# A change to a kernel

A Trainium2 kernel in raw Bass. Each change is traced through the code before it is run; then its result is given, and at the end why.

## The inputs

From the reference program:

~~~python
kernel_name = 'mk_seq_preln_d2_jaxref_r8_6cfa47'
~~~

The reference program's inputs, by name, type and shape:

~~~text
L0_attn_x: float32 [2, 1024, 256]
L0_attn_w_qkv: float32 [768, 256]
L0_attn_w_proj: float32 [256, 256]
L0_attn_b_proj: float32 [256]
L0_ffn_Wg: float32 [2, 256]
L0_ffn_W0a: float32 [512, 256]
L0_ffn_b0a: float32 [512]
L0_ffn_W0b: float32 [256, 512]
L0_ffn_b0b: float32 [256]
L0_ffn_W1a: float32 [512, 256]
L0_ffn_b1a: float32 [512]
L0_ffn_W1b: float32 [256, 512]
L0_ffn_b1b: float32 [256]
L1_attn_Wq: float32 [256, 2048]
L1_attn_bq: float32 [2048]
L1_attn_Wk: float32 [256, 2048]
L1_attn_bk: float32 [2048]
L1_attn_Wv: float32 [256, 2048]
L1_attn_bv: float32 [2048]
L1_attn_Wo: float32 [2048, 256]
L1_attn_bo: float32 [256]
L1_ffn_w1: float32 [1024, 256]
L1_ffn_b1: float32 [1024]
L1_ffn_w2: float32 [256, 1024]
L1_ffn_b2: float32 [256]
~~~

## The kernel

This version passes the check below. Parts that the changes do not touch are left out, as marked.

~~~python
from contextlib import ExitStack
import concourse.bass as bass
from concourse import mybir
from concourse.alu_op_type import AluOpType as ALU
ACT = mybir.ActivationFunctionType
AX = mybir.AxisListType
F32 = mybir.dt.float32
F32R = mybir.dt.float32r
P = 128
B, T, C = 2, 1024, 256
TB = T // P
NT = B * TB
CH = C // P
G = 512
NG = B * T // G
TPG = G // P
EPS_LN = 1e-5
H0, D0 = 8, 32
HPH = P // D0
VW = D0 + 1
NW = P + HPH
EPS_A = 1e-15
H1, D1 = 16, 128
SCALE = float(D1) ** -0.5
QH = 4
QUADS = H1 // QH
KB = B + B * CH
XW = C + 2
F0, F1 = 512, 1024
FT = 4
UNITS = 2 * NG
def hidden(k, g, e):
    return [("H", k, g, e, f) for f in range(FT)]
def outputs(k, g, e):
    return [("Y", k, g, e, q) for q in range(2)]
def weave(main, *extra):
    plan = []
    for n, item in enumerate(main):
        plan.append(item)
        plan += extra[n] if n < len(extra) else []
    return plan
def make_plan():
    plan = [("S", 0, 0), ("W", "qkv"), ("N", 0, 0), ("T", 0, 0), ("S", 0, 1), ("kv", 0), ("N", 0, 1), ("kv", 1), ("vk", 0),
            ("T", 0, 1), ("kv", 2), ("vk", 1), ("kv", 3), ("vk", 2), ("q", 0), ("S", 0, 2), ("kv", 4), ("vk", 3), ("q", 1),
            ("kv", 5), ("vk", 4), ("N", 0, 2), ("q", 2), ("kv", 6), ("vk", 5), ("q", 3), ("kv", 7), ("vk", 6),
            ("T", 0, 2), ("vk", 7), ("S", 0, 3), ("kv", 8), ("bd", 0), ("kv", 9), ("vk", 8), ("N", 0, 3), ("W", "proj")]
    plan += weave([("kv", 10), ("vk", 9), ("kv", 11), ("vk", 10), ("kv", 12), ("vk", 11), ("kv", 13),
                   ("vk", 12), ("kv", 14), ("vk", 13), ("kv", 15), ("vk", 14)],
                  [("nd", 0)], [("T", 0, 3), ("W", "wg"), ("nd", 1)], [("W", "w0a")], [("nd", 2)],
                  [("W", "w0b")], [("nd", 3)], [("OT", 0), ("W", "w1a"), ("nd", 4)], [("pr", 0), ("W", "w1b"), ("nd", 5)],
                  [("pr", 1)], [("S", 1, 0), ("nd", 6)], [("N", 1, 0)], [("nd", 7)])
    plan += [("T", 1, 0), ("vk", 15), ("q", 4), ("bd", 1), ("q", 5), ("OT", 1), ("q", 6), ("q", 7)]
    plan += weave(hidden(1, 0, 0), [("gate", 0), ("pr", 2)], [("mk", 0), ("pr", 3), ("S", 1, 1)], [("nd", 8)],
                  [("mb", 0), ("nd", 9)])
    plan += weave(hidden(1, 0, 1), [("nd", 10), ("N", 1, 1)], [("nd", 11)], [("OT", 2), ("nd", 12)],
                  [("nd", 13), ("T", 1, 1)])
    plan += weave(outputs(1, 0, 0), [("pr", 4), ("nd", 14)], [("pr", 5), ("nd", 15)])
    plan += weave(hidden(1, 1, 0), [("OT", 3), ("gate", 1), ("S", 1, 2)], [("pr", 6)], [("N", 1, 2)], [("pr", 7), ("mk", 1), ("mb", 1)])
    plan += weave(outputs(1, 0, 1), [("S", 1, 3)], [("wo", 0)])
    plan += weave(hidden(1, 1, 1), [("T", 1, 2)], [], [("wo", 1)], [("wo", 2), ("gate", 2)])
    plan += weave(outputs(1, 1, 0), [("N", 1, 3)], [("wo", 3)])
    plan += weave(hidden(1, 2, 0), [], [], [], [("mk", 2), ("mb", 2), ("wo", 4)])
    plan += weave(outputs(1, 1, 1), [("S", 2, 0)])
    plan += weave(hidden(1, 2, 1), [("T", 1, 3)], [("N", 2, 0)], [("wo", 5)], [("gate", 3)])
    plan += weave(outputs(1, 2, 0), [("R", 2, 0)], [("S", 2, 1)])
    plan += weave(hidden(1, 3, 0), [("wo", 6)], [("N", 2, 1)], [], [("mk", 3), ("mb", 3)])
    plan += weave(outputs(1, 2, 1), [("wo", 7)], [("R", 2, 1)])
    plan += weave(hidden(1, 3, 1), [("S", 2, 2)], [], [], [("N", 2, 2), ("ws",)])
    plan += weave(outputs(1, 3, 0), [("R", 2, 2)], [("gr", 0)])
    plan += weave(outputs(1, 3, 1), [], [("S", 2, 3), ("gr", 1), ("N", 2, 3), ("qw", "k", 0), ("evG", 0), ("evR", 0)])
    plan += [("gr", 2), ("R", 2, 3), ("qw", "v", 0), ("gr", 3), ("qw", "q", 0), ("evG", 1), ("kb", 0, 0), ("kb", 0, 1)]
    plan += weave([("kb", 0, i) for i in range(2, KB)], [("evR", 1)], [], [("fa", 0)], [("qw", "k", 1)])
    between = {0: [[("fa", 3)], [("fs",)], [("ft", 0)], [("ft", 1)]], 1: [[("ft", 2)], [("ft", 3)], [("ft", 4)], [("S", 3, 0)]],
               2: [[("ft", 5)], [], [("ft", 6)], [("ft", 7)]]}
    for Q in range(QUADS):
        plan += [("s", Q, 0), ("s", Q, 1)]
        if Q < QUADS - 1:
            bt = between[Q]
            extra = {0: [("fa", 1)], 1: [], 2: [("N", 3, 0)]}[Q], {0: [("fa", 2)], 1: [], 2: [("T", 3, 0)]}[Q]
            plan += [("z", Q, 0), ("kb", Q + 1, 0), ("p", Q, 0), ("z", Q, 1)] + extra[0] + [("kb", Q + 1, 1)]
            plan += extra[1] + [("p", Q, 1), ("t", Q, 0), ("kb", Q + 1, 2), ("z", Q, 2), ("t", Q, 1)]
            plan += [("qw", "q", Q + 1)] + bt[0] + [("z", Q, 3), ("kb", Q + 1, 3), ("o", Q, 0)] + bt[1]
            plan += [("qw", "v", Q + 1), ("kb", Q + 1, 4)] + bt[2] + [("kb", Q + 1, 5)]
            plan += ([("qw", "k", Q + 2)] if Q + 2 < QUADS else []) + [("o", Q, 1)] + bt[3]
    h = hidden(3, 0, 0)
    plan += [("z", 3, 0), ("p", 3, 0), h[0], ("z", 3, 1), ("t", 3, 0), ("p", 3, 1), ("z", 3, 2), h[1], ("t", 3, 1), h[2],
             ("z", 3, 3), ("S", 3, 2), ("o", 3, 0), h[3], ("o", 3, 1), ("N", 3, 2)]
    plan += weave(hidden(3, 0, 1), [], [], [("T", 3, 2)])
    plan += outputs(3, 0, 0)
    plan += weave(hidden(3, 2, 0), [("S", 3, 1)], [], [("N", 3, 1)])
    plan += outputs(3, 0, 1)
    plan += weave(hidden(3, 2, 1), [("T", 3, 1)], [("S", 3, 3)])
    plan += weave(outputs(3, 2, 0), [("N", 3, 3)])
    plan += hidden(3, 1, 0) + outputs(3, 2, 1)
    plan += weave(hidden(3, 1, 1), [("T", 3, 3)])
    plan += outputs(3, 1, 0) + hidden(3, 3, 0) + outputs(3, 1, 1) + hidden(3, 3, 1) + outputs(3, 3, 0) + outputs(3, 3, 1)
    return plan
PLAN = make_plan()
assert len(set(PLAN)) == len(PLAN)
assert [i[1:] for i in PLAN if i[0] == "S"] == [i[1:] for i in PLAN if i[0] == "N"]
AT = {item: n for n, item in enumerate(PLAN)}
def earlier(kind, item, **fixed):
    return sum(1 for n in PLAN[:AT[item]] if n[0] == kind and all(n[int(k[1:])] == v for k, v in fixed.items()))
def turn(item):
    return earlier("T", item) + earlier("OT", item)
def transformer(nc, x_in, wqkv, wproj, bproj, wg, w0a, b0a, w0b, b0b, w1a, b1a, w1b, b1b,
                wq, wk, wv, wo, bk, bqc, bvc, bo, f1, fb1, f2, fb2, ident_in, out):
    with ExitStack() as ctx:
        def place(name, shape, dt, at):
            where = (at[0] + 31) // 32 * 32
            size = 4
            for n in shape[1:]:
                size *= n
            at[0] = where + size
            return nc.alloc_sbuf_tensor_at(name, shape, dt, offset=where)
        def sem(name):
            return ctx.enter_context(nc.semaphore(name))
# ... lines 118 to 159 left out
        def ffn_buffers(tag, at):
            hf, hh, hl = place(f"hf{tag}", [P, 2, G], F32, at), [], []
            for e in range(2):
                hh.append(place(f"hh{tag}{e}", [P, FT, G], F32R, at))
                hl.append(place(f"hl{tag}{e}", [P, FT, G], F32R, at))
            return hf, hh, hl
# ... lines 166 to 177 left out
        BD = place("BD", [P, CH, NW], F32, lin)
# ... lines 179 to 196 left out
        S = place("S", [P, QH, B, D1], F32, ovr)
# ... lines 198 to 228 left out
        FF = {1: ff0, 3: ff1}
        ps = ctx.enter_context(nc.psum_tensor("ps", [P, 8, 512], F32))
# ... lines 231 to 238 left out
        xT_filled, xT_hi, xT_lo = sem("xT_filled"), sem("xT_hi"), sem("xT_lo")
# ... lines 240 to 258 left out
        gr_filled, gr_hi, gr_lo = sem("gram_filled"), sem("gram_hi"), sem("gram_lo")
# ... lines 260 to 264 left out
        s_filled, s_ready, s_max, s_neg = sem("s_filled"), sem("s_ready"), sem("s_max"), sem("s_neg")
# ... lines 266 to 269 left out
        def wait(eng, s, v):
            if v > 0:
                eng.wait_ge(s, v)
        def f32(ap):
            return ap.bitcast(F32)
        def x_final(k, g):
            if k == 0:
                return x_in_s[g], 16
            if k == 1:
                return x1_added, 2 * (g + 1)
            if k == 2:
                return y_added[1], 2 * (unit_of(1, g, 1) + 1)
            return o_added, QUADS * (1 + g % 2)
        def unit_of(k, g, e):
            return earlier("H", ("H", k, g, e, 0), _1=k) // FT
        def ring_free(k, g):
            n = earlier("N", ("N", k, g)) - 2
            if n < 0:
                return xn_ready, 0
            k2, g2 = [i[1:] for i in PLAN if i[0] == "N"][n]
            if k2 == 2:
                return xr_lo, g2 + 1
            return xT_filled, CH * (turn(("T", k2, g2)) + 1)
        def buffers_free(eng, k, u):
            if k == 1 and u == 0:
                for w in wshape:
                    eng.wait_ge(w0_lo[w], 1)
            if k == 3 and u == 0:
                for w in "kqv":
                    eng.wait_ge(w_lo[w], QUADS)
                eng.wait_ge(b_filled, KB * QUADS)
            if k == 3 and u == 1:
                eng.wait_ge(s_filled, 2 * QUADS)
                eng.wait_ge(z_filled, QH * QUADS)
        def bias_turn(k, g):
            return sum(1 for n in PLAN[:AT[("N", k, g)] + 1] if n[0] == "N" and n[1] != 1)
        def slot(k, g):
            return earlier("N", ("N", k, g)) % 2
        def span(g):
            return slice(g % 2 * G, (g % 2 + 1) * G)
        def gram_bank(b):
            return 4 if b == 0 else 0
        def key_bank(Q, i):
            return (6 if Q == 0 else 0) + i % 2
        block = ctx.enter_context(nc.Block())
        @block.sync
        def _(sp):
            xv = x_in.rearrange("b (p t) c -> p b t c", p=P)
            def load_x(g):
                sp.dma_start(x[:, g * TPG:(g + 1) * TPG, :],
                             xv[:, g // 2, g % 2 * TPG:(g % 2 + 1) * TPG, :]).then_inc(x_in_s[g], 16)
            load_x(0)
            sp.dma_start(ident[:], ident_in).then_inc(id_in, 16)
            sp.dma_start(raw0["qkv"][:], wqkv.rearrange("(c p) n -> p c n", p=P)).then_inc(w0_in["qkv"], 16)
            load_x(1)
            sp.dma_start(rows0[:, 0, :], bproj.partition_broadcast(P)).then_inc(cst_in, 16)
            load_x(2)
            load_x(3)
            sp.dma_start(raw0["proj"][:], wproj.rearrange("(c p) n -> p c n", p=P)).then_inc(w0_in["proj"], 16)
            sp.dma_start(wgs[:], wg.rearrange("(c p) n -> p c n", p=P)).then_inc(cst_in, 16)
            for dst, src in ((b0as[:], b0a), (b1as[:], b1a), (fb1s[:], fb1), (bqcs[:], bqc), (bvcs[:], bvc),
                             (rows0[:, 1, :], b0b.partition_broadcast(P)), (rows0[:, 2, :], b1b.partition_broadcast(P)),
                             (rows1[:, 0, :], bo.partition_broadcast(P)), (rows1[:, 1, :], fb2.partition_broadcast(P))):
                sp.dma_start(dst, src).then_inc(cst_in, 16)
            for k, src in (("w0a", w0a), ("w0b", w0b), ("w1a", w1a), ("w1b", w1b)):
                sp.dma_start(raw0[k][:], src.rearrange("(c p) n -> p c n", p=P)).then_inc(w0_in[k], 16)
# ... lines 336 to 338 left out
            def load_quad(k, Q):
                w = {"q": wq, "k": wk, "v": wv}[k]
                wait(sp, w_lo[k], Q)
                sp.dma_start(raw[k][:], w.rearrange("(c p) n -> p c n", p=P)[:, :, Q * 512:(Q + 1) * 512])\
                  .then_inc(raw_in[k], 16)
# ... lines 344 to 364 left out
        def _(pool):
# ... lines 366 to 368 left out
            for item in PLAN:
                kind, *at = item
                if kind == "W":
                    k, = at
                    pool.wait_ge(w0_hi[k], 1)
                    if k == "wg":
                        nc.gpsimd.tensor_tensor(wgp[:, :, 2:4], wgs[:], f32(wgp[:, :, 0:2]),
                                                ALU.subtract).then_inc(w0_lo[k], 1)
                    else:
                        nc.gpsimd.tensor_tensor(wl0[k][:], raw0[k][:], f32(wh0[k][:]),
                                                ALU.subtract).then_inc(w0_lo[k], 1)
                elif kind == "S":
                    n = earlier("S", item)
                    pool.wait_ge(var_ready, n + 1)
                    nc.gpsimd.tensor_tensor(rstd[:, n % 2, :], vare[:, n % 2, :], mhalf[:],
                                            ALU.pow).then_inc(rstd_ready, 1)
                elif kind == "N" and at[0] != 1:
                    k, g = at
                    n = earlier("N", item)
                    if n == 0:
                        pool.wait_ge(cst_in, 16 * 11)
                    pool.wait_ge(xn_ready, TPG * (n + 1))
                    row = {0: rows0[:, 0:1, :], 2: rows1[:, 0:1, :], 3: rows1[:, 1:2, :]}[k]
                    xs = x[:, g * TPG:(g + 1) * TPG, :]
                    nc.gpsimd.tensor_tensor(xs, xs, row.to_broadcast([P, TPG, C]), ALU.add).then_inc(biased, 1)
                elif kind == "H":
                    k, g, e, f = at
                    u = unit_of(k, g, e)
                    i = FT * u + f
                    hf, hh, hl = FF[k]
                    if f == 0:
# ... lines 400 to 402 left out
                    nc.gpsimd.tensor_tensor(hl[u % 2][:, f, :], hf[:, i % 2, :], f32(hh[u % 2][:, f, :]),
                                            ALU.subtract).then_inc(h_lo[k], 1)
                elif kind == "wo":
                    t, = at
                    pool.wait_ge(wo_hi, t + 1)
                    nc.gpsimd.tensor_tensor(wol[:, t, :], woraw[:, t, :], f32(woh[:, t, :]),
                                            ALU.subtract).then_inc(wo_lo, 1)
                elif kind == "R":
                    k, g = at
# ... lines 412 to 414 left out
                    nc.gpsimd.tensor_tensor(xrl[g // 2][:, tiles, 0:C], xn[:, n * TPG:(n + 1) * TPG, :],
                                            f32(xrh[g // 2][:, tiles, 0:C]), ALU.subtract).then_inc(xr_lo, 1)
                elif kind == "qw":
                    k, Q = at
                    pool.wait_ge(w_hi[k], Q + 1)
                    nc.gpsimd.tensor_tensor(wl[k][:], raw[k][:], f32(wh[k][:]), ALU.subtract).then_inc(w_lo[k], 1)
                elif kind == "kb" and at[1] < B * CH:
                    Q, i = at
# ... lines 423 to 425 left out
                    nc.gpsimd.tensor_tensor(Bl[:, b, c, :], Bf[:, n % 2, :], f32(Bh[:, b, c, :]),
                                            ALU.subtract).then_inc(b_lo, 1)
                elif kind == "z":
                    Q, h = at
                    n = QH * Q + h
                    pool.wait_ge(z_hi, n + 1)
                    nc.gpsimd.tensor_tensor(Zl[:, h, :, :], Zf[:, n % 2, :].rearrange("p (b c) -> p b c", b=B),
                                            f32(Zh[:, h, :, :]), ALU.subtract).then_inc(z_lo, 1)
        @block.scalar
        def _(act):
            act.wait_ge(ones_set, 2)
            nc.scalar.activation(ones[:], onesf[:], ACT.Copy).then_inc(ones_set, 1)
            for item in PLAN:
                kind, *at = item
                if kind == "W":
                    k, = at
                    if k == "wg":
                        act.wait_ge(cst_in, 16 * 11)
                        nc.scalar.activation(wgp[:, :, 0:2], wgs[:], ACT.Copy).then_inc(w0_hi[k], 1)
                    else:
                        act.wait_ge(w0_in[k], 16)
                        nc.scalar.activation(wh0[k][:], raw0[k][:], ACT.Copy).then_inc(w0_hi[k], 1)
                elif kind in ("T", "OT"):
                    n = turn(item)
                    for c in range(CH):
                        act.wait_ge(xT_filled, CH * n + c + 1)
                        if kind == "T":
                            k, g = at
                            if k == 3 and g // 2 == 1:
                                act.wait_ge(f_tern, 2 * FT)
                            dst = xTh[g // 2][:, c, span(g)]
                        else:
                            wait(act, pr_filled, 2 * at[0])
                            dst = Oh[:, c, :]
                        nc.scalar.activation(dst, ps[:, 6 + c, :], ACT.Copy).then_inc(xT_hi, 1)
                elif kind == "kv":
                    i, = at
                    act.wait_ge(kv_filled, i + 1)
                    wait(act, kv_used, i - 1)
                    nc.scalar.activation(Kh[:, i % 2, :], ps[:, i % 2, 0:C], ACT.Relu)
                    nc.scalar.activation(Vh0[:, i % 2, :, 0:D0],
                                         ps[:, i % 2, C:2 * C].rearrange("p (h d) -> p h d", d=D0),
                                         ACT.Copy).then_inc(kv_hi, 1)
                elif kind == "q":
                    i, = at
                    h, ch = i % 4 // 2, i % 2
                    act.wait_ge(q_filled, i + 1)
                    nc.scalar.activation(Qh[:, h, ch * G:(ch + 1) * G], ps[:, 4 + i % 2, :], ACT.Relu).then_inc(q_hi, 1)
                elif kind == "bd":
                    act.wait_ge(bd_done, at[0] + 1)
                    nc.scalar.activation(BDh[:], BD[:], ACT.Copy).then_inc(bd_hi, 1)
                elif kind == "H":
                    k, g, e, f = at
# ... lines 479 to 490 left out
                elif kind == "wo":
                    t, = at
                    act.wait_ge(pr_filled, NT // 2)
                    act.wait_ge(wo_in, 32)
                    nc.scalar.activation(woh[:, t, :], woraw[:, t, :], ACT.Copy).then_inc(wo_hi, 1)
                elif kind == "R":
                    k, g = at
                    n = slot(k, g)
                    act.wait_ge(xn_ready, TPG * (earlier("N", ("N", k, g)) + 1))
                    act.wait_ge(h_filled[1], FT * (unit_of(1, g // 2 * 2 + 1, 1) + 1))
                    nc.scalar.activation(xrh[g // 2][:, g % 2 * TPG:(g % 2 + 1) * TPG, 0:C],
                                         xn[:, n * TPG:(n + 1) * TPG, :], ACT.Copy).then_inc(xr_hi, 1)
                elif kind == "ws":
                    act.wait_ge(ws_filled, 1)
                    nc.scalar.activation(wosum[:], ps[:, 4, :].rearrange("p (s c) -> p s c", s=2),
                                         ACT.Copy).then_inc(ws_read, 1)
                elif kind == "evR":
                    b, = at
                    for c in range(CH):
                        nc.scalar.activation(Rh[:, c, :, b, :],
                                             ps[:, gram_bank(b) + 2 + c, :].rearrange("p (s c) -> p s c", s=2),
                                             ACT.Copy).then_inc(gr_hi, 1)
                elif kind == "evG":
                    b, = at
                    act.wait_ge(gr_filled, b + 1)
                    for c in range(CH):
                        nc.scalar.activation(Gh[:, b, c, :], ps[:, gram_bank(b) + c, 0:C], ACT.Copy).then_inc(gr_hi, 1)
                    if b == B - 1:
                        act.wait_ge(sx_ready, B * CH)
                        nc.scalar.activation(sxh[:], sx[:].rearrange("p c (b a) -> p c b a", a=1).to_broadcast([P, CH, B, P]),
                                             ACT.Copy).then_inc(sx_hi, 1)
                elif kind == "qw":
                    k, Q = at
# ... lines 524 to 527 left out
                    wait(act, used, n)
                    nc.scalar.activation(wh[k][:], raw[k][:], ACT.Copy).then_inc(w_hi[k], 1)
                elif kind == "kb" and at[1] < B * CH:
                    Q, i = at
                    n = B * CH * Q + i
                    act.wait_ge(b_taken, KB * Q + i + 1)
                    wait(act, s_filled, 2 * Q)
                    nc.scalar.activation(Bh[:, i // CH, i % CH, :], Bf[:, n % 2, :], ACT.Copy).then_inc(b_hi, 1)
                elif kind == "s":
                    Q, a = at
# ... lines 538 to 542 left out
                elif kind == "z":
# ... lines 544 to 547 left out
                    nc.scalar.activation(Zh[:, h, :, :], Zf[:, n % 2, :].rearrange("p (b c) -> p b c", b=B),
                                         ACT.Copy).then_inc(z_hi, 1)
                elif kind == "t":
                    Q, a = at
                    act.wait_ge(t_filled, 2 * Q + a + 1)
                    wait(act, o_filled, 2 * (Q - 1) + a + 1)
                    nc.scalar.activation(PTh[:, a, :, :, :], ps[:, 6 + a, :].rearrange("p (h b q) -> p h b q", h=2, b=B),
                                         ACT.Copy).then_inc(pt_hi, 1)
                elif kind == "fa":
                    j, = at
# ... lines 558 to 563 left out
        def _(dve):
            chain = [0]
            def link(ins):
                chain[0] += 1
                ins.then_inc(dve_chain, 1)
                dve.wait_ge(dve_chain, chain[0])
# ... lines 570 to 575 left out
            for item in PLAN:
# ... lines 577 to 590 left out
                elif kind == "N":
# ... lines 592 to 594 left out
                    wait(dve, *ring_free(k, g))
                    if k == 3 and slot(k, g) == 1:
                        dve.wait_ge(f_tern, 2 * FT)
                    for i in range(TPG):
                        nc.vector.tensor_scalar(xn[:, (n % 2) * TPG + i, :], x[:, g * TPG + i, :],
                                                mv[:, n % 2, i, 0:1], rstd[:, n % 2, i:i + 1],
                                                ALU.subtract, ALU.mult).then_inc(xn_ready, 1)
                elif kind in ("T", "OT"):
                    n = turn(item)
                    for c in range(CH):
                        dve.wait_ge(xT_hi, CH * n + c + 1)
                        if kind == "T":
                            hi, lo = (m[at[1] // 2][:, c, span(at[1])] for m in (xTh, xTl))
                        else:
                            hi, lo = Oh[:, c, :], Ol[:, c, :]
                        nc.vector.tensor_tensor(lo, ps[:, 6 + c, :], f32(hi), ALU.subtract).then_inc(xT_lo, 1)
                elif kind == "kv":
                    i, = at
                    dve.wait_ge(kv_hi, i + 1)
                    nc.vector.scalar_tensor_tensor(Kl[:, i % 2, :], ps[:, i % 2, 0:C], 0.0, f32(Kh[:, i % 2, :]),
                                                   ALU.max, ALU.subtract)
                    nc.vector.tensor_tensor(Vl0[:, i % 2, :, 0:D0],
                                            ps[:, i % 2, C:2 * C].rearrange("p (h d) -> p h d", d=D0),
                                            f32(Vh0[:, i % 2, :, 0:D0]), ALU.subtract).then_inc(kv_lo, 1)
                elif kind == "q":
                    i, = at
                    h, ch = i % 4 // 2, i % 2
                    dve.wait_ge(q_hi, i + 1)
                    nc.vector.scalar_tensor_tensor(Ql[:, h, ch * G:(ch + 1) * G], ps[:, 4 + i % 2, :], 0.0,
                                                   f32(Qh[:, h, ch * G:(ch + 1) * G]),
                                                   ALU.max, ALU.subtract).then_inc(q_lo, 1)
                elif kind == "bd":
                    b, = at
# ... lines 628 to 636 left out
                    dve.wait_ge(bd_hi, b + 1)
                    nc.vector.tensor_tensor(BDl[:], BD[:], f32(BDh[:]), ALU.subtract).then_inc(bd_lo, 1)
                elif kind == "nd":
                    t, = at
                    dve.wait_ge(nd_filled, t + 1)
                    if t % TPG == 0 and t >= 2 * TPG:
                        dve.wait_ge(xT_filled, CH * (turn(("OT", t // TPG - 2)) + 1))
                    nd = ps[:, 5, 0:CH * NW].rearrange("p (h n) -> p h n", h=CH)
                    wait(dve, o_norm, t)
# ... lines 646 to 712 left out
                elif kind == "evR":
                    b, = at
                    for c in range(CH):
                        dve.wait_ge(gr_hi, 2 * CH * b + CH + c + 1)
                        nc.vector.tensor_tensor(Rl[:, c, :, b, :],
                                                ps[:, gram_bank(b) + 2 + c, :].rearrange("p (s c) -> p s c", s=2),
                                                f32(Rh[:, c, :, b, :]), ALU.subtract).then_inc(gr_lo, 1)
                elif kind == "evG":
                    b, = at
                    dve.wait_ge(gr_filled, b + 1)
                    for c in range(CH):
                        dve.wait_ge(gr_hi, 2 * CH * b + c + 1)
                        nc.vector.tensor_copy(sx[:, c, b:b + 1], ps[:, gram_bank(b) + c, C:C + 1]).then_inc(sx_ready, 1)
                        nc.vector.tensor_tensor(Gl[:, b, c, :], ps[:, gram_bank(b) + c, 0:C], f32(Gh[:, b, c, :]),
                                                ALU.subtract).then_inc(gr_lo, 1)
                    if b == B - 1:
                        dve.wait_ge(sx_hi, 1)
                        nc.vector.tensor_tensor(sxl[:], sx[:].rearrange("p c (b a) -> p c b a", a=1).to_broadcast([P, CH, B, P]),
                                                f32(sxh[:]), ALU.subtract).then_inc(sx_lo, 1)
                elif kind == "kb":
                    Q, i = at
                    if Q == 0 and i == 0:
                        dve.wait_ge(bk_in, 16)
                    dve.wait_ge(b_filled, KB * Q + i + 1)
                    row = bkr[:, Q * 512:(Q + 1) * 512]
                    bank = ps[:, key_bank(Q, i), :]
                    if i >= B * CH:
                        wait(dve, s_ready, 2 * Q)
                        nc.vector.scalar_tensor_tensor(ksum[:, i - B * CH, :], row, float(T), bank, ALU.mult,
                                                       ALU.add).then_inc(b_taken, 1)
# ... lines 743 to 748 left out
                elif kind == "s":
                    Q, a = at
                    n = 2 * Q + a
                    dve.wait_ge(s_filled, n + 1)
                    dve.wait_ge(b_taken, KB * (Q + 1))
                    wait(dve, t_filled, n - 1)
                    for h in (2 * a, 2 * a + 1):
                        last = nc.vector.scalar_tensor_tensor(
                            S[:, h, :, :], ksum[:, :, h * D1:(h + 1) * D1], bqcs[:, Q * QH + h:Q * QH + h + 1],
                            ps[:, 2 + a, h % 2 * B * D1:(h % 2 + 1) * B * D1].rearrange("p (b n) -> p b n", b=B),
                            ALU.mult, ALU.add)
                    last.then_inc(s_ready, 1)
                    hs = slice(2 * a, 2 * a + 2)
                    dve.wait_ge(s_ready, n + 1)
                    nc.vector.reduce_max(mx[:, hs, :], S[:, hs, :, :], AX.X).then_inc(s_max, 1)
                    dve.wait_ge(s_max, n + 1)
# ... lines 765 to 786 left out
                elif kind == "t":
                    Q, a = at
                    dve.wait_ge(pt_hi, 2 * Q + a + 1)
                    nc.vector.tensor_tensor(PTl[:, a, :, :, :], ps[:, 6 + a, :].rearrange("p (h b q) -> p h b q", h=2, b=B),
                                            f32(PTh[:, a, :, :, :]), ALU.subtract).then_inc(pt_lo, 1)
                elif kind == "o":
                    Q, a = at
# ... lines 794 to 805 left out
                elif kind == "ft":
# ... lines 807 to 815 left out
                    nc.vector.scalar_tensor_tensor(t, r, thr[:, i:i + 1], below, ALU.is_gt,
                                                   ALU.subtract).then_inc(f_tern, 1)
        @block.tensor
        def _(pe):
            mm = nc.tensor.matmul
            def product(dst, terms):
                for i, (a, b) in enumerate(terms):
                    last = mm(dst, a, b, start=(i == 0), stop=(i == len(terms) - 1))
                return last
            def three(ah, al, bh, bl):
                return [(ah, bh), (ah, bl), (al, bh)]
            def x_tile(t):
                s = slice(t % TB * P, (t % TB + 1) * P)
                return [(xTh[t // TB][:, c, s], xTl[t // TB][:, c, s]) for c in range(CH)]
            pe.wait_ge(id_in, 16)
            pe.wait_ge(ones_set, 3)
            for item in PLAN:
                kind, *at = item
                if kind in ("T", "OT"):
                    n = turn(item)
                    if kind == "T":
                        rows, done, src, r = xn_ready, TPG * earlier("N", ("N", *at)), xn, slot(*at)
                        wait(pe, o_added, earlier("o", item))
                    else:
                        rows, done, src, r = o_norm, TPG * at[0], on, at[0] % 2
                    for c in range(CH):
                        wait(pe, xT_lo, CH * (n - 1) + c + 1)
                        for t in range(TPG):
                            pe.wait_ge(rows, done + t + 1)
                            last = nc.tensor.transpose(ps[:, 6 + c, t * P:(t + 1) * P],
                                                       src[:, r * TPG + t, c * P:(c + 1) * P], ident[:])
                        last.then_inc(xT_filled, 1)
                elif kind == "kv":
                    i, = at
                    if i == 0:
                        pe.wait_ge(w0_lo["qkv"], 1)
                    if i % TPG == 0:
                        pe.wait_ge(xT_lo, CH * (turn(("T", 0, i // TPG)) + 1))
                    wait(pe, kv_lo, i - 1)
                    terms = []
                    for c, (xh_, xl_) in enumerate(x_tile(i)):
                        terms += three(xh_, xl_, wh0["qkv"][:, c, C:3 * C], wl0["qkv"][:, c, C:3 * C])
# ... lines 858 to 871 left out
                elif kind == "q":
# ... lines 873 to 875 left out
                    if i % 2 == 0:
                        wait(pe, x1_added, earlier("pr", item))
                    else:
                        wait(pe, o_norm, earlier("nd", item))
                        wait(pe, mask_ready, earlier("gate", item))
                    if i % 4 == 0 and b:
                        pe.wait_ge(o_norm, TB * b)
                    if h == 0:
                        pe.wait_ge(xT_lo, CH * (turn(("T", 0, 2 * b + ch)) + 1))
                    terms = []
                    for c in range(CH):
# ... lines 887 to 889 left out
                elif kind == "nd":
# ... lines 891 to 894 left out
                    wait(pe, o_norm, t)
                    wait(pe, mask_ready, earlier("gate", item))
                    s = slice(t % TB * P, (t % TB + 1) * P)
                    for h in range(CH):
# ... lines 899 to 901 left out
                elif kind == "pr":
                    i, = at
                    if i == 0:
                        pe.wait_ge(w0_lo["proj"], 1)
                    pe.wait_ge(xT_lo, CH * (turn(("OT", i // 2)) + 1))
                    pe.wait_ge(q_lo, earlier("q", item))
                    wait(pe, x1_added, i)
                    for tt in range(2):
# ... lines 910 to 915 left out
                elif kind == "gate":
                    g, = at
                    if g == 0:
                        pe.wait_ge(w0_lo["wg"], 1)
                    pe.wait_ge(xT_lo, CH * (turn(("T", 1, g)) + 1))
                    wait(pe, o_norm, earlier("nd", item))
                    wait(pe, q_lo, earlier("q", item))
                    wait(pe, mask_ready, g)
                    for t in range(TPG):
# ... lines 925 to 929 left out
                elif kind == "H":
                    k, g, e, f = at
                    u = unit_of(k, g, e)
                    i = FT * u + f
                    pe.wait_ge(xT_lo, CH * (turn(("T", k, g)) + 1))
                    if u < 2 and f == 0:
                        if k == 1:
                            pe.wait_ge(w0_lo[("w0a", "w1a")[e]], 1)
                            pe.wait_ge(kv_lo, NT)
                        else:
                            pe.wait_ge(f_tern, 2 * FT)
                            pe.wait_ge(b_taken, KB * QUADS)
                    wait(pe, h_act[k], i - 1)
                    terms = []
# ... lines 944 to 952 left out
                elif kind == "Y":
# ... lines 954 to 957 left out
                    if u < 2 and q == 0:
# ... lines 959 to 961 left out
                        else:
                            pe.wait_ge(s_ready, 2 * QUADS)
                    wait(pe, y_added[k], 2 * (u - 1) + q + 1)
                    for tt in range(2):
# ... lines 966 to 984 left out
                elif kind == "gr":
# ... lines 986 to 989 left out
                    if g == 0:
                        pe.wait_ge(ws_read, 1)
                        pe.wait_ge(mask_ready, NG)
                        pe.wait_ge(xT_lo, CH * (turn(("T", 1, NG - 1)) + 1))
                    if g == 2:
                        pe.wait_ge(h_act[1], FT * UNITS)
                        pe.wait_ge(y_added[1], 2 * UNITS)
                    for t in range(g * TPG, (g + 1) * TPG):
                        i = t % TB
                        for c in range(CH):
                            cs = slice(c * P, (c + 1) * P)
                            for bank, rh, rl, w in ((gram_bank(b) + c, xrh[b][:, i, :], xrl[b][:, i, :], XW),
                                                    (gram_bank(b) + 2 + c, woh[:, i, :], wol[:, i, :], 2 * C)):
                                for n, (a, r) in enumerate(three(xrh[b][:, i, cs], xrl[b][:, i, cs], rh, rl)):
                                    last = mm(ps[:, bank, 0:w], a, r, start=(i == 0 and n == 0),
                                              stop=(i == TB - 1 and n == 2))
                    if g % 2:
                        last.then_inc(gr_filled, 1)
                elif kind == "kb":
                    Q, i = at
                    n = KB * Q + i
                    if Q == 0:
                        pe.wait_ge(gr_lo, 2 * CH if i < CH else 3 * CH)
                    if i == 0:
                        pe.wait_ge(w_lo["k"], Q + 1)
                    if n == B * CH:
                        pe.wait_ge(sx_lo, 1)
                    wait(pe, b_taken, n - 1)
                    terms = []
                    for c in range(CH):
                        if i >= B * CH:
                            a = (sxh[:, c, i - B * CH, :], sxl[:, c, i - B * CH, :])
                        else:
                            b, cs = i // CH, slice(i % CH * P, (i % CH + 1) * P)
                            a = (Gh[:, b, c, cs], Gl[:, b, c, cs])
                        terms += three(*a, wh["k"][:, c, :], wl["k"][:, c, :])
                    product(ps[:, key_bank(Q, i), :], terms).then_inc(b_filled, 1)
                elif kind == "s":
                    Q, a = at
                    n = 2 * Q + a
                    pe.wait_ge(b_lo, B * CH * (Q + 1))
                    pe.wait_ge(w_lo["q"], Q + 1)
                    wait(pe, s_ready, n - 1)
                    for h in (2 * a, 2 * a + 1):
                        hs = slice(h * D1, (h + 1) * D1)
                        terms = []
                        for c in range(CH):
                            terms += three(wh["q"][:, c, hs], wl["q"][:, c, hs], Bh[:, :, c, hs], Bl[:, :, c, hs])
                        last = product(ps[:, 2 + a, h % 2 * B * D1:(h % 2 + 1) * B * D1], terms)
                    last.then_inc(s_filled, 1)
                elif kind == "z":
                    Q, h = at
                    n = QH * Q + h
                    pe.wait_ge(w_lo["v"], Q + 1)
                    if n == 0:
                        pe.wait_ge(gr_lo, 2 * CH * B)
                    wait(pe, z_ready, n - 1)
                    wait(pe, thr_ready, earlier("fs", item))
                    hs = slice(h * D1, (h + 1) * D1)
                    terms = []
# ... lines 1050 to 1053 left out
                elif kind == "t":
# ... lines 1055 to 1057 left out
                    wait(pe, o_added, n - 1)
                    wait(pe, xT_lo, CH * turn(item))
                    for i in range(2 * B):
                        last = nc.tensor.transpose(ps[:, 6 + a, i * D1:(i + 1) * D1], S[:, 2 * a + i // B, i % B, :], ident[:])
# ... lines 1062 to 1072 left out
                elif kind == "fs":
                    pe.wait_ge(f_abs, 4)
                    pe.wait_ge(z_ready, (earlier("z", item) - 1) // 2 * 2 + 1)
                    mm(ps[:, 4, 0:4], onesf[:], asum[:], start=True, stop=True).then_inc(f_sum, 1)
def kernel(**inputs):
# ... lines 1078 to 1097 left out
    for name, v in arrays.items():
        data[f"in_{name}"] = np.ascontiguousarray(v)
        args.append(nc.dram_tensor(f"in_{name}", v.shape, mybir.dt.from_np(v.dtype), kind="ExternalInput").ap())
    args.append(nc.dram_tensor("out", (B, T, C), F32, kind="ExternalOutput").ap())
# ... lines 1102 to 1104 left out
~~~

## The check

Each version is built for the chip and then run in the instruction-level simulator with its race detector on. The run must end, and the outputs must be finite and agree with the reference within bounds. A version can fail by a data race, a semaphore race, a deadlock, NaN or inf, wrong values, a read of memory that it has not written, or a refusal by the build. The simulator fills memory that was never written with NaN and refuses most reads of bytes that still belong to an earlier tile.

## Change 1, to the kernel above

~~~diff
--- before.py
+++ after.py
@@ -51,9 +51,9 @@
                   [("pr", 1)], [("S", 1, 0), ("nd", 6)], [("N", 1, 0)], [("nd", 7)])
     plan += [("T", 1, 0), ("vk", 15), ("q", 4), ("bd", 1), ("q", 5), ("OT", 1), ("q", 6), ("q", 7)]
     plan += weave(hidden(1, 0, 0), [("gate", 0), ("pr", 2)], [("mk", 0), ("pr", 3), ("S", 1, 1)], [("nd", 8)],
-                  [("mb", 0), ("nd", 9)])
+                  [("nd", 9)])
     plan += weave(hidden(1, 0, 1), [("nd", 10), ("N", 1, 1)], [("nd", 11)], [("OT", 2), ("nd", 12)],
-                  [("nd", 13), ("T", 1, 1)])
+                  [("nd", 13), ("T", 1, 1), ("mb", 0)])
     plan += weave(outputs(1, 0, 0), [("pr", 4), ("nd", 14)], [("pr", 5), ("nd", 15)])
     plan += weave(hidden(1, 1, 0), [("OT", 3), ("gate", 1), ("S", 1, 2)], [("pr", 6)], [("N", 1, 2)], [("pr", 7), ("mk", 1), ("mb", 1)])
     plan += weave(outputs(1, 0, 1), [("S", 1, 3)], [("wo", 0)])
@@ -69,16 +69,16 @@
     plan += weave(outputs(1, 3, 0), [("R", 2, 2)], [("gr", 0)])
     plan += weave(outputs(1, 3, 1), [], [("S", 2, 3), ("gr", 1), ("N", 2, 3), ("qw", "k", 0), ("evG", 0), ("evR", 0)])
     plan += [("gr", 2), ("R", 2, 3), ("qw", "v", 0), ("gr", 3), ("qw", "q", 0), ("evG", 1), ("kb", 0, 0), ("kb", 0, 1)]
-    plan += weave([("kb", 0, i) for i in range(2, KB)], [("evR", 1)], [], [("fa", 0)], [("qw", "k", 1)])
-    between = {0: [[("fa", 3)], [("fs",)], [("ft", 0)], [("ft", 1)]], 1: [[("ft", 2)], [("ft", 3)], [("ft", 4)], [("S", 3, 0)]],
+    plan += weave([("kb", 0, i) for i in range(2, KB)], [], [("evR", 1)], [("fa", 0)], [("qw", "k", 1)])
+    between = {0: [[("fa", 3)], [], [], [("fs",), ("ft", 0), ("ft", 1)]], 1: [[("ft", 2)], [("ft", 3)], [("ft", 4)], [("S", 3, 0)]],
                2: [[("ft", 5)], [], [("ft", 6)], [("ft", 7)]]}
     for Q in range(QUADS):
-        plan += [("s", Q, 0), ("s", Q, 1)]
+        plan += [("s", Q, 0)] + [("N", 3, 0)] * (Q == 2) + [("s", Q, 1)]
         if Q < QUADS - 1:
             bt = between[Q]
-            extra = {0: [("fa", 1)], 1: [], 2: [("N", 3, 0)]}[Q], {0: [("fa", 2)], 1: [], 2: [("T", 3, 0)]}[Q]
-            plan += [("z", Q, 0), ("kb", Q + 1, 0), ("p", Q, 0), ("z", Q, 1)] + extra[0] + [("kb", Q + 1, 1)]
-            plan += extra[1] + [("p", Q, 1), ("t", Q, 0), ("kb", Q + 1, 2), ("z", Q, 2), ("t", Q, 1)]
+            extra = {0: [("fa", 1), ("fa", 2)], 1: [], 2: [("T", 3, 0)]}[Q]
+            plan += [("z", Q, 0), ("kb", Q + 1, 0)] + extra + [("p", Q, 0), ("z", Q, 1), ("kb", Q + 1, 1)]
+            plan += [("p", Q, 1), ("t", Q, 0), ("kb", Q + 1, 2), ("z", Q, 2), ("t", Q, 1)]
             plan += [("qw", "q", Q + 1)] + bt[0] + [("z", Q, 3), ("kb", Q + 1, 3), ("o", Q, 0)] + bt[1]
             plan += [("qw", "v", Q + 1), ("kb", Q + 1, 4)] + bt[2] + [("kb", Q + 1, 5)]
             plan += ([("qw", "k", Q + 2)] if Q + 2 < QUADS else []) + [("o", Q, 1)] + bt[3]
~~~

### Trace

1. The diff, hunk by hunk.
 - `("mb", 0)` moves from the end of `hidden(1, 0, 0)` to after `("T", 1, 1)` at the end of `hidden(1, 0, 1)`.
 - `("evR", 1)` moves from after `("kb", 0, 2)` to after `("kb", 0, 3)`. It touches PSUM banks 2 and 3, Rh, Rl, `gr_hi` and `gr_lo`.
 - `("fs",)` and `("ft", 0)` move behind `("o", 0, 1)`, beside `("ft", 1)`. They touch bank 4, `f_sum`, `thr_ready` and `f_tern`.
 - `("N", 3, 0)` moves between `("s", 2, 0)` and `("s", 2, 1)`. It touches xn, `xn_ready` and the Pool bias add.
 - `fa` 1 and 2 move ahead of `("p", 0, 0)`, and `("T", 3, 0)` ahead of `("p", 2, 0)` (banks 6 and 7).

2. Do the plan's assertions hold? `[("N", 3, 0)] * (Q == 2)` adds the item once, at Q = 2, and the old place in `extra` is gone. `("T", 3, 0)` occurs once, as do `fa` 1 and 2. `("S", 3, 0)` is last in Q = 1, so it still precedes `("N", 3, 0)`, and the S and N sequences keep equal order. Both assertions hold.

3. `("mb", 0)`. Its branches fall in left-out lines. It stays after `("mk", 0)` and before `outputs(1, 0, 0)`. Printed waits that count plan items use kinds such as "gate", "nd" and "pr", none of them `mb`. The printed lines show no broken count, and the rest is not decidable here.

4. `fs`. TensorE waits `f_abs` at 4 and `z_ready` at `(earlier("z", item) - 1) // 2 * 2 + 1`. With four z items before it, that is 3 // 2 * 2 + 1 = 3. It writes `ps[:, 4, 0:4]`. The next z, (1, 0), waits `thr_ready` at `earlier("fs", item)` = 1, whereas z (0, 3) asks for 0, as before. `fa` 3 precedes `fs`, so no circular wait appears in the printed lines. The `ft` waits are partly left out.

5. `("N", 3, 0)` and `("T", 3, 0)`. TensorE at T waits `o_added` at `earlier("o", item)` = 4, which o (1, 1) reaches, and `xn_ready` from `earlier("N", ...)`, which recomputes. Slot and ring counts come from the order of N items, which did not change. `x_final` for `k == 3`, g = 0 is `o_added` 4, met before Q = 2 starts. Next, t (2, 0) waits `xT_lo` at `CH * turn(item)`, and `turn` now and earlier both count that T, so banks 6 and 7 are released by DVE before the transposes. This closes for the printed part.

6. `("evR", 1)`: do the counts on `gr_hi` and `gr_lo` survive? Those semaphores are raised in the order evG 0, evR 0, evG 1, evR 1, two each. The move leaves that order: `gr_lo` reaches 2, 4, 6, 8. kb (0, 0) and (0, 1) ask for `2 * CH` = 4, so R0 in banks 6 and 7 is read out before bank 6 is overwritten. kb (0, 2) onwards ask for 6, which evG 1 gives. z with n = 0 asks for 8. DVE in evR 1 waits `gr_hi` at 2·2·1 + 2 + c + 1 = 7 and 8, raised by ACT in evR 1. No count is off.

7. Bank reuse behind evR 1. `gram_bank(1)` is 0, so evR 1 has ACT and DVE read `ps[:, gram_bank(b) + 2 + c, :]`, banks 2 and 3. The next writer of these banks is TensorE in `s`: `ps[:, 2 + a, ...]`, bank 2 for s (0, 0) and bank 3 for s (0, 1). Which wait holds it back? For n = 0: `pe.wait_ge(b_lo, B * CH * (Q + 1))` = 4, `pe.wait_ge(w_lo["q"], 1)`, and `wait(pe, s_ready, n - 1)` with -1, which emits nothing. For n = 1 the last is 0 and again emits nothing.

8. What did `b_lo` >= 4 imply earlier? The fourth rise is Pool's share of kb (0, 3), fed by ACT's Bh copy, which waits `b_taken` at `KB * Q + i + 1` = 4. DVE raises `b_taken` to 4 in its kb (0, 3) branch. In the old plan DVE and ACT both issued evR 1 before kb (0, 3). The Trainium skill's PSUM page says the ScalarE and VectorE queues are strict FIFO, so the reads of banks 2 and 3 stood ahead of the fourth `b_taken` and `b_hi`.

9. And now? The DVE order is kb (0, 2), kb (0, 3), evR 1, kb (0, 4). The ACT order is kb (0, 2), kb (0, 3), evR 1. Everything that feeds the fourth `b_lo` is issued ahead of evR 1 on both engines. DVE lines 743 to 748 and Pool lines 423 to 425 are left out, but the DVE ones also stand before DVE's evR 1, so they cannot carry its completion. Pool has no evR branch; the seen producers give it no later news.

10. Could TensorE learn of evR 1 by its other waits before s (0, 0)? kb (0, 4), n = 4: `wait(pe, b_taken, n - 1)` = 3, `gr_lo` at 6, and `sx_lo` at 1, which DVE raises in evG 1, earlier than evR 1. kb (0, 5), n = 5: `b_taken` at 4, the kb (0, 3) rise, still before evR 1. A demand of 5 would have meant DVE's kb (0, 4), behind evR 1, but nothing asks for it. `w_lo["q"]` at 1 belongs to `("qw", "q", 0)`, planned before evG 1. `fa` 0 and `("qw", "k", 1)` have no TensorE wait here. `gr_lo` at 8 is first asked by z (0, 0), which TensorE issues after s (0, 0) and s (0, 1).

11. So once kb (0, 3) passes through ACT and Pool, TensorE may start the s (0, 0) products into bank 2 and go on into bank 3, while ACT evR 1 or DVE's `nc.vector.tensor_tensor(Rl[:, c, :, b, :], ps[:, gram_bank(b) + 2 + c, :]...` still read them. No semaphore path orders the two. The skill's PSUM page counts a TensorE write against another engine's access to the same bank and quadrant as a collision, so even disjoint columns would not excuse it, and here the columns overlap: s writes all 512 of the bank. Rh and Rl could also take score values, a later consequence.

12. Weighing. Semaphore counts are intact and no cycle of waits appears in the printed lines, so a hang is not supported. Operands are the same as before, so a build refusal is not supported either. The missing order on banks 2 and 3 is structural and holds on every schedule, although actual overlap depends on timing; a detector that follows semaphore order would report it at s (0, 0) or s (0, 1) against evR 1, before any output is compared. The forecast is a data race on PSUM.

Verdict before the run: it fails with a data race (chance of passing: 6 in 100).

### Result

The version failed with a data race.

~~~text
PsumBankConflict: PSUM bank conflict (core 0): PE WRITE(ps) and the earlier DVE READ(ps) both use PSUM bank 2, partitions 0-31, and nothing orders them: the earlier instruction is DVE instruction #449 and engine PE is only synchronized with DVE instructions through #448.
Prior Instruction I-1976 : DVE TensorTensor wait:S[gram_hi]>=7 out=[dt.float32r@Rl_127_set+256:[[2048, 128], [512, 2], [1, 256]]] in=[dt.float32@ps_set+1024:[[4096, 128], [1, 512]], dt.float32@Rh_126_set+256:[[2048, 128], [512, 2], [1, 256]]] op=AluOpType.subtract  update:S[gram_lo]++1
Current Instruction I-4272 :  PE Matmult wait:S[wq_lo]>=1 out=[dt.float32@ps_set+1024:[[4096, 128], [1, 256]]] in=[dt.float32r@Bh_149_set:[[2048, 128], [1024, 2], [1, 128]], dt.float32r@whq_141_set:[[1024, 128], [1, 128]]] start_tensor_calc=True stop_tensor_calc=False tile_size=(128, 128) tile_position=(0, 0) 
~~~

## Trying a fix

Step 11 found this, resting on steps 7 to 10: DVE #449, waiting `gram_hi` at 7, is the c = 0 read of evR 1 in bank 2, and I-4272 is s (0, 0). The repair must make TensorE wait for `gr_lo` at 8; waiting there keeps the moved `evR`.

~~~diff
--- before.py
+++ after.py
@@ -1028,4 +1028,6 @@
                     Q, a = at
                     n = 2 * Q + a
+                    if n == 0:
+                        pe.wait_ge(gr_lo, 2 * CH * B)
                     pe.wait_ge(b_lo, B * CH * (Q + 1))
                     pe.wait_ge(w_lo["q"], Q + 1)
~~~

The eighth `gr_lo` follows both DVE reads of evR 1, and DVE waited for `gr_hi` at 8, so the ACT reads are covered too. Bank 3 follows in TensorE order. No cycle arises: evR 1 needs only gr 3 and items planned before s (0, 0). The remaining risk is a second fault from the moved `fs`, `fa`, `N` or `T` items, whose left-out branches run after this point. Chance of passing: 83 in 100.

The patched version passed the check.

The passing run confirms the cause and shows no second fault; the patched version was not run on a chip. The patch cures the race, and the moved `evR` stays. It gives up overlap of s (0, 0) with the bank 3 reads: s (0, 0) needs `gr_lo` at 7, s (0, 1) needs 8. So the try's "must" is too strict: `gr_lo` at 7 and then 8 would do, and so did the old place of `evR`. The forecast counts `T` among items with left-out branches, but its branches are printed. The other hunks were not tested alone.

## Why change 1 failed

The Trainium skill's PSUM page gives the rule: two engines in one bank and quadrant at once raise `PSUM_COLLISION`, and readers mostly get wrong data. Before the change no wait ahead of `s` named the readout of these banks; the wait on `b_lo` at 4 covered it only because evR 1 stood ahead of kb (0, 3) on ACT and DVE. A chip would be harmed when the two overlap or when `s` writes first (not run).

The trace in hindsight. The forecast of a data race was right. Steps 7 to 10 decided it: they listed the TensorE waits before s (0, 0) and showed that none reaches evR 1. The message settles the doubt of step 9 about the left-out DVE and Pool lines, since TensorE was synchronized only up to the instruction before the read. Step 3 on `mb` and parts of steps 4 and 5 rested on left-out lines, and the failing run says nothing about places after the race. The patched version passed with all those moves in place, so the check found no fault in them. The race on bank 3, s (0, 1) against evR 1, was not reported but follows from the same missing wait; the wait added in the patched version covers it.

To carry over. When a plan item that reads a PSUM bank moves behind another item, list every wait that the next writer's engine makes before the write, and check that the moved read on each engine is ordered before one of them, directly or through the waits of other engines.
